# A change to a kernel

A Trainium2 kernel in raw Bass. Each change is traced through the code before it is run; then its result is given, and at the end why.

## The inputs

The reference program's inputs, by name, type and shape:

~~~text
x: float32 [3125, 64]
src: int32 [103125]
dst: int32 [103125]
edge_attr_3: float32 [103125, 3]
L0_gnn_W: float32 [64, 64]
L0_gnn_c: float32 [1]
L1_gnn_W: float32 [64]
L1_gnn_a: float32 [128]
L2_gnn_Wd1: float32 [3, 64]
L2_gnn_bd1: float32 [64]
L2_gnn_g1: float32 [64]
L2_gnn_b1: float32 [64]
L2_gnn_Wd2: float32 [64, 64]
L2_gnn_bd2: float32 [64]
L2_gnn_g2: float32 [64]
L2_gnn_b2: float32 [64]
L2_gnn_W1: float32 [64, 64]
L2_gnn_W2: float32 [64, 64]
L2_gnn_W3: float32 [64, 64]
L3_gnn_W1_l: float32 [64, 128]
L3_gnn_W1_r: float32 [64, 128]
L3_gnn_b1: float32 [128]
L3_gnn_W3_l: float32 [128, 64]
L3_gnn_W3_r: float32 [128, 64]
L3_gnn_b3: float32 [64]
~~~

## The kernel

This version passes the check below. Parts that the changes do not touch are left out, as marked.

~~~python
from contextlib import ExitStack
import concourse.bass as bass
import numpy as np
from concourse import mybir
P = 128
N = 3125
E = 103125
F = 64
NBK = -(-N // P)
NP = NBK * P
PADN = NP - 1
CT = 4
# ... lines 13 to 17 left out
BANK = 512
# ... lines 19 to 23 left out
AX = mybir.AxisListType
# ... lines 25 to 27 left out
I32 = mybir.dt.int32
# ... lines 29 to 34 left out
    def sb(name, shape, dt=F32):
        return ctx.enter_context(nc.sbuf_tensor(name, shape, dt))
    def ps(name, shape):
        return ctx.enter_context(nc.psum_tensor(name, shape, F32))
    def sem(name, pool_dma=False):
        if pool_dma:
            return nc.alloc_semaphore(name)
        used.append(ctx.enter_context(nc.semaphore(name)))
        return used[-1]
# ... lines 44 to 63 left out
        then = Count(dve, step)
        V, TS = nc.vector, nc.vector.tensor_scalar
# ... lines 66 to 95 left out
HI = NITEM // 2
def edge_tables(nc, d, k):
    with ExitStack() as ctx:
        sb, ps, sem = tools(nc, ctx)
# ... lines 100 to 129 left out
        tps = ctx.enter_context(nc.psum_tensor("tps", [P, 2, 4, BANK], F32))
        loaded = sem("ends_loaded")
# ... lines 132 to 138 left out
        ranged, started, spotted, based, placed, picked, unpicked, taken, listed, rows_ready = (
# ... lines 140 to 142 left out
        centred = sem("wd1_centred")
        w_turned = sem("wd1_turned")
        prods = sem("wd1_prods")
# ... lines 146 to 148 left out
        rooted = sem("form_root")
# ... lines 150 to 157 left out
        with nc.Block() as block:
# ... lines 159 to 176 left out
                nc.tensor.matmul(tps[:, 0, 0, 2:3], k["ones"][0:WPART, :], rng[0:WPART, 2:3], start=True,
                                 stop=True).then_inc(started, 1)
# ... lines 179 to 200 left out
                nc.tensor.matmul(tps[:, 1, 1, 0:10], k["ones"][0:F, :], prod[:, :], start=True,
                                 stop=True).then_inc(gram_ready, 1)
# ... lines 203 to 210 left out
            def _(dve):
# ... lines 212 to 263 left out
                both = [tps[:, j, 2:4, 0:HI] for j in range(2)]
# ... lines 265 to 353 left out
        _, _, sem = tools(nc, ctx)
# ... lines 355 to 393 left out
LN_EPS = 1e-5
# ... lines 395 to 401 left out
        self.eng, self.sem, self.n, self.at = eng, sem, 0, {}
# ... lines 403 to 415 left out
def spread(col, w=F):
    return col.unsqueeze(2).to_broadcast([P, NBK, w])
def turn_blocks(pe, nc, k, psum, nodes, width, last_sem):
    for b in range(NBK):
        last = nc.tensor.transpose(psum[0:width, b // 4, (b % 4) * P:(b % 4 + 1) * P], nodes[:, b, 0:width],
                                   k["ident"][:, :])
# ... lines 422 to 424 left out
        last = nc.tensor.transpose(psum[:, b // 7, (b % 7) * width:(b % 7 + 1) * width],
                                   cols[0:width, b * P:(b + 1) * P], k["ident"][0:width, 0:width])
    last.then_inc(last_sem, 1)
def norm_sq(nc, then, out, v, sq, name=None):
    then(nc.vector.tensor_tensor(sq[:, :, :], v, v, ALU.mult))
    then(nc.vector.tensor_reduce(out, sq[:, :, :], AX.X, ALU.add), name)
def limit_norm(nc, then, v, nrm, t, lim, c2=None):
# ... lines 432 to 445 left out
    then(nc.vector.scalar_tensor_tensor(out=out, in0=out, scalar=0.5, in1=small, op0=ALU.mult, op1=ALU.subtract))
# ... lines 447 to 449 left out
def layernorm_stats(nc, then, v, sq, m, var, name):
    then(nc.vector.tensor_reduce(m, v, AX.X, ALU.add))
    then(nc.vector.tensor_scalar(m, m, 1 / F, None, ALU.mult))
    then(nc.vector.tensor_tensor(v, v, spread(m), ALU.subtract))
    then(nc.vector.tensor_tensor(sq[:, :, :], v, v, ALU.mult))
    then(nc.vector.tensor_reduce(var, sq[:, :, :], AX.X, ALU.add))
    then(nc.vector.tensor_scalar(var, var, 1 / F, LN_EPS, ALU.mult, ALU.add), name)
def hyperbolic_nodes(nc, d, k):
    with ExitStack() as ctx:
        sb, ps, sem = tools(nc, ctx)
# ... lines 460 to 465 left out
        col = sb("n_col", [P, 14, NBK])
        ss, nr, t1, t2, th, pn, at, small, lnp, lnm, y, nu, by, lim = (col[:, i, :] for i in range(14))
        pt = ps("n_pt", [P, 7, BANK])
        loaded, dsem, asem = sem("l0_loaded"), sem("l0_dve"), sem("l0_act")
# ... lines 470 to 474 left out
        with nc.Block() as block:
# ... lines 476 to 559 left out
            def _(act):
                at_ = steps["dve"]
# ... lines 562 to 589 left out
            def _(pe):
                at_ = steps["dve"]
# ... lines 592 to 614 left out
    lo, hi = PARTS[part]
# ... lines 616 to 620 left out
    lo, hi = n, n + HALF + 1
# ... lines 622 to 637 left out
def pair_distances(nc, d, k):
    with ExitStack() as ctx:
        sb, ps, sem = tools(nc, ctx)
# ... lines 641 to 658 left out
        loaded, turned_stored = ([sem(f"pd_{x}{s}") for s in range(2)] for x in ("loaded", "turned_stored"))
        stored = [sem(f"pd_stored{s}") for s in range(3)]
        prods, clipped, raised, lowered, topped, root, joined, fixed, penned, leasted, turned, evacuated = (
            sem(f"pd_{x}") for x in ("prods", "clipped", "raised", "lowered", "topped", "root", "joined", "fixed",
                                     "penned", "leasted", "turned", "evacuated"))
# ... lines 664 to 682 left out
        with nc.Block() as block:
# ... lines 684 to 768 left out
                    nc.tensor.matmul(dn[:, g % 2, 0:w], k["ones"][:, :], dg[:, g % 2, 0:w],
                                     start=True, stop=True).then_inc(row, 1)
            @block.scalar
            def _(act):
# ... lines 773 to 784 left out
                def root_of(n):
                    act.wait_ge(root, 2 * n + 1)
                    nc.scalar.sqrt(m[:, n % 2, :], m[:, n % 2, :]).then_inc(root, 1)
# ... lines 788 to 800 left out
                nc.scalar.sqrt(topc[:, 0, :], topc[:, 0, :]).then_inc(top_rooted, 1)
# ... lines 802 to 807 left out
            def _(dve):
                V = nc.vector
                def clip(n, c):
                    at = 0
                    for part, lo, hi in own_pieces(n):
                        w = (hi - lo) * P
                        if part == c:
                            if n >= 2:
                                dve.wait_ge(joined, n - 1)
                            dve.wait_ge(prods, NS * n + (hi - 1) // 4 + 1)
# ... lines 818 to 823 left out
                def own(n):
# ... lines 825 to 868 left out
                for g, (lo, hi) in enumerate(FOURS):
                    dve.wait_ge(top_turned, g + 1)
                    V.tensor_reduce(topc[:, 0, lo:hi], tp[:, g % 2, 0:(hi - lo) * P].rearrange("p (b e) -> p b e", e=P),
                                    AX.X, ALU.min).then_inc(top_taken, 1)
# ... lines 873 to 886 left out
        last = nc.tensor.matmul(acc[0:rows, i, 0:w], k["zeros"][:, 0:rows], k["zeros"][:, 0:w],
                                start=True, stop=False, skip_group_check=True)
    return last
def near_sums(nc, d, k):
    with ExitStack() as ctx:
        sb, ps, sem = tools(nc, ctx)
# ... lines 893 to 897 left out
        logged, zed, exped, weighed, summed, done = (
            sem(f"ns_{x}") for x in ("logged", "zed", "exped", "weighed", "summed", "done"))
        with nc.Block() as block:
            @block.sync
            def _(sp):
                for n in range(NBK):
                    rows = slice(n * P, (n + 1) * P)
                    if n >= 4:
                        sp.wait_ge(summed, n - 3)
                    sp.dma_start(ring[:, n % 4, :], d["near"][rows, :]).then_inc(near_loaded[n % 4], 16)
                    if n >= 3:
                        sp.wait_ge(weighed, 2 * (n - 2))
                    sp.dma_start(cnt[:, n % 3, :], d["counts"][rows, :]).then_inc(cnt_loaded[n % 3], 16)
            @block.scalar
            def _(act):
# ... lines 913 to 916 left out
                def exponential(n, c):
                    here = ring[:, n % 4, columns(c)]
                    act.wait_ge(zed, 2 * n + c + 1)
                    nc.scalar.activation(here, here, ACT.Exp, scale=k["cc"][:, 4:5]).then_inc(exped, 1)
# ... lines 921 to 931 left out
            def _(dve):
                def less_top(n, c):
                    here = ring[:, n % 4, columns(c)]
                    dve.wait_ge(logged, 2 * n + c + 1)
                    nc.vector.tensor_tensor(here, here, k["toprow"][:, columns(c)], ALU.subtract).then_inc(zed, 1)
# ... lines 937 to 949 left out
            def _(pe):
                zero_sums(nc, k, acc, W65)
                for n in range(NBK):
# ... lines 953 to 958 left out
                    last.then_inc(summed, 1)
                nc.tensor.matmul(acc[0:1, 6, BANK - 1:BANK], k["zeros"][:, 0:1], k["zeros"][:, 0:1],
                                 start=False, stop=True, skip_group_check=True).then_inc(done, 1)
def add_weighed(nc, pe, h, s, acc, val, w_, weighed, val_ready, summed):
    pe.wait_ge(val_ready[s], h + 1)
    for c, (lo, hi) in enumerate(PARTS):
# ... lines 965 to 969 left out
        last.then_inc(summed[s], 1)
# ... lines 971 to 975 left out
def end_hyperbolic(nc, d, k):
    with ExitStack() as ctx:
        sb, ps, sem = tools(nc, ctx)
        v = sb("eh_v", [P, NBK, F])
        t = sb("eh_t", [P, NBK, F])
        col = sb("eh_col", [P, 7, NBK])
        den, ss, nr, t1, th, t2, zn = (col[:, i, :] for i in range(7))
        pb = ps("eh_pb", [P, 4, BANK])
        back, dsem, asem = sem("eh_back"), sem("eh_dve"), sem("eh_act")
# ... lines 985 to 987 left out
        with nc.Block() as block:
# ... lines 989 to 992 left out
            def _(dve):
# ... lines 994 to 996 left out
                def answered():
                    a[0] += 1
                    dve.wait_ge(asem, a[0])
                dve.wait_ge(back, 1)
                for g in range(4):
                    lo, hi = 7 * g, min(NBK, 7 * g + 7)
                    rows = pb[:, g, 0:(hi - lo) * W65].rearrange("p (b f) -> p b f", f=W65)
# ... lines 1004 to 1027 left out
            def _(act):
                at_ = steps["dve"]
                act.wait_ge(dsem, at_["elu"])
                nc.scalar.activation(t[:, :, :], t[:, :, :], ACT.Exp).then_inc(asem, 1)
                act.wait_ge(dsem, at_["z_sq"])
                nc.scalar.sqrt(nr, ss).then_inc(asem, 1)
                act.wait_ge(dsem, at_["zn"])
                nc.scalar.activation(th, zn, ACT.Tanh, scale=rc).then_inc(asem, 1)
                act.wait_ge(dsem, at_["var"])
                nc.scalar.sqrt(nr, t2).then_inc(asem, 1)
def take_edges(nc, d, k):
    with ExitStack() as ctx:
        sb, ps, sem = tools(nc, ctx)
# ... lines 1041 to 1045 left out
        copied, loaded, compared, reduced, summed, kept = (
            sem(f"te_{x}") for x in ("copied", "loaded", "compared", "reduced", "summed", "kept"))
        with nc.Block() as block:
            @block.sync
            def _(sp):
# ... lines 1051 to 1054 left out
                sp.dma_start(d["dst"][0:1].unsqueeze(0), d["dst_given"][0:1].unsqueeze(0)).then_inc(copied, 16)
# ... lines 1056 to 1061 left out
            def _(dve):
# ... lines 1063 to 1065 left out
                nc.vector.tensor_reduce(fall[:, :], falls[:, :], AX.X, ALU.add).then_inc(reduced, 1)
                dve.wait_ge(summed, 1)
                nc.vector.tensor_copy(k["unsorted"][:, :], fp[:, 0:1]).then_inc(kept, 1)
            @block.tensor
            def _(pe):
                pe.wait_ge(reduced, 1)
                nc.tensor.matmul(fp[:, 0:1], fall[:, :], k["ones"][:, 0:1], start=True, stop=True).then_inc(summed, 1)
def sort_edges(nc, d, k):
    with ExitStack() as ctx:
        sb, ps, sem = tools(nc, ctx)
# ... lines 1076 to 1085 left out
        before = sb("so_before", [P, P], F16)
# ... lines 1087 to 1092 left out
        loaded, made, masks_ready, step, shifted = (
            sem(f"so_{x}") for x in ("loaded", "made", "masks_ready", "step", "shifted"))
# ... lines 1095 to 1097 left out
        sent = sem("so_sent", pool_dma=True)
        accv = acc[:, :, :].rearrange("p a b -> p (a b)")[:, 0:NP]
        with nc.Block() as block:
# ... lines 1101 to 1159 left out
            def _(dve):
                falls = dve.value_load(k["unsorted"][0:1, 0:1], min_val=0, max_val=EP)
                with dve.If(falls > 0):
# ... lines 1163 to 1167 left out
                    with dve.Fori(0, NT) as t:
                        dve.wait_ge(used, t)
                        TS(hot[:, :], k["iota16"][:, :], dsh[:, bass.ds(t, 1)], None, ALU.is_equal).then_inc(hots, 1)
# ... lines 1171 to 1175 left out
                    first = then.n
                    with dve.Fori(0, NT) as t:
                        dve.wait_ge(used, t + NT)
                        TS(hot[:, :], k["iota16"][:, :], dsh[:, bass.ds(t, 1)], None, ALU.is_equal).then_inc(hots, 1)
# ... lines 1180 to 1183 left out
                        dve.wait_ge(step, 2 * t + first + 1)
                        V.tensor_reduce(place[:, bass.ds(t, 1)], tmp[:, :], AX.X, ALU.add).then_inc(step, 1)
                        dve.wait_ge(step, 2 * t + first + 2)
# ... lines 1187 to 1189 left out
                    first = then.n
                    with dve.Fori(0, NT) as t:
                        dve.wait_ge(sent, 80 * t)
                        one = bass.ds(t, 1)
# ... lines 1194 to 1199 left out
                        TS(pl[:, 1:2], place[:, one], 1.0, None, ALU.add).then_inc(shifted, 1)
# ... lines 1201 to 1206 left out
def counts(nc, d, k):
    with ExitStack() as ctx:
        sb, ps, sem = tools(nc, ctx)
# ... lines 1210 to 1228 left out
        with nc.Block() as block:
            @block.vector
            def _(dve):
# ... lines 1232 to 1239 left out
                with dve.Fori(0, NBATCH // RING) as h:
                    for s in range(RING):
# ... lines 1242 to 1246 left out
                        for i in range(BATCH):
                            TS(src_hot[:, s, i, 0:PART].unsqueeze(1), k["iota16"][:, 0:PART].unsqueeze(1),
                               k["col_key"][:, bass.ds(BATCH * b + i, 1)], None, ALU.is_equal).then_inc(hot, 1)
# ... lines 1250 to 1340 left out
def finish_norm(nc, act, dsem, at_, asem, nr, var):
    act.wait_ge(dsem, at_["var"])
    nc.scalar.sqrt(nr, var).then_inc(asem, 1)
def attention_rows(nc, d, k):
    with ExitStack() as ctx:
        sb, ps, sem = tools(nc, ctx)
# ... lines 1347 to 1354 left out
        loaded, dsem, turned, evac, prod = (sem(f"ar_{x}") for x in ("loaded", "dve", "turned", "evac", "prod"))
        steps = {}
        with nc.Block() as block:
            @block.sync
            def _(sp):
                sp.dma_start(wrow[:, :], d["W1"].unsqueeze(0).to_broadcast([P, F])).then_inc(loaded, 16)
                sp.dma_start(a2row[:, :], d["a1"][F:2 * F].unsqueeze(0).to_broadcast([P, F])).then_inc(loaded, 16)
                sp.dma_start(a1[:, :], d["a1"][0:F].unsqueeze(1)).then_inc(loaded, 16)
# ... lines 1363 to 1392 left out
def score_sums(nc, d, k):
    with ExitStack() as ctx:
        sb, ps, sem = tools(nc, ctx)
# ... lines 1396 to 1400 left out
        val_ready, summed = ([sem(f"ss_{x}{s}") for s in range(2)] for x in ("val_ready", "summed"))
        loaded, bent, exped, weighed = ([[sem(f"ss_{x}{s}_{c}") for c in range(2)] for s in range(2)]
                                        for x in ("loaded", "bent", "exped", "weighed"))
        waited = sem("ss_waited")
        done = sem("ss_done")
        with nc.Block() as block:
            @block.sync
            def _(sp):
                def load(h, s):
                    rows = bass.ds((2 * h + s) * P, P)
                    for c in range(2):
# ... lines 1412 to 1414 left out
                        sp.dma_start(cnt[:, s, cs], d["counts"][rows, cs]).then_inc(loaded[s][c], 16)
                over_blocks(sp, load)
            @block.gpsimd
            def _(pool):
                def body(h, s):
                    pool.wait_ge(summed[s], 2 * h)
# ... lines 1421 to 1424 left out
            def _(act):
                def bend(h, s):
# ... lines 1427 to 1429 left out
                    nc.scalar.activation(z[:, s, cs], k["toprow"][:, cs], ACT.Relu,
                                         bias=k["sdst"][:, 0, bass.ds(2 * h + s, 1)]).then_inc(bent[s][0], 1)
                def exp(h, s, c):
# ... lines 1433 to 1435 left out
                    nc.scalar.activation(z[:, s, cs], z[:, s, cs], ACT.Exp, scale=0.8,
                                         bias=k["sdst"][:, 1, bass.ds(2 * h + s, 1)]).then_inc(exped[s][c], 1)
# ... lines 1438 to 1449 left out
            def _(dve):
# ... lines 1451 to 1455 left out
                def weigh(h, s, c):
# ... lines 1457 to 1459 left out
                    dve.wait_ge(summed[s], 2 * h)
# ... lines 1461 to 1476 left out
def end_attention(nc, d, k):
    with ExitStack() as ctx:
        sb, ps, sem = tools(nc, ctx)
# ... lines 1480 to 1484 left out
        col = sb("ea_col", [P, 4, NBK])
        den, nr, t1, t2 = (col[:, i, :] for i in range(4))
        pb = ps("ea_pb", [P, 7, BANK])
        back, dsem, asem, loaded, turned, evac, prod, kept, stored = (
# ... lines 1489 to 1493 left out
        with nc.Block() as block:
# ... lines 1495 to 1502 left out
            def _(dve):
# ... lines 1504 to 1506 left out
                for g in range(4):
                    lo, hi = 7 * g, min(NBK, 7 * g + 7)
                    rows = pb[:, g, 0:(hi - lo) * W65].rearrange("p (b f) -> p b f", f=W65)
# ... lines 1510 to 1513 left out
                elu(nc, then, lambda: dve.wait_ge(asem, 1), v[:, :, :], t[:, :, :])
                then(nc.vector.tensor_tensor(x[:, :, :], x[:, :, :], v[:, :, :], ALU.add))
                layernorm_stats(nc, then, x[:, :, :], t, t1, t2, "var")
                dve.wait_ge(asem, 2)
# ... lines 1518 to 1520 left out
            def _(act):
                at_ = steps["dve"]
                act.wait_ge(dsem, at_["elu"])
                nc.scalar.activation(t[:, :, :], t[:, :, :], ACT.Exp).then_inc(asem, 1)
                finish_norm(nc, act, dsem, at_, asem, nr, t2)
# ... lines 1526 to 1557 left out
ROW = 2 * F
QT0, QT1 = 6, 7
assert 2 * (QT0 + QT1) == NBK + 1 and NCH >= 4 * NBK
def quarter(h, s):
    block = (h >> 1).with_bounds(min_val=0, max_val=NBK - 1) if not isinstance(h, int) else h >> 1
    first = (h & 1).with_bounds(min_val=0, max_val=1) if not isinstance(h, int) else h & 1
    n = (QT0, QT1)[s]
    return bass.ds(block * P, P), bass.ds(first * (2 * QT0 * P) + s * QT0 * P, n * P), n
def edge_softmax(nc, d, k):
    with ExitStack() as ctx:
        sb, ps, sem = tools(nc, ctx)
        idx = sb("es_idx", [P, 2, 2, CT], I32)
# ... lines 1570 to 1579 left out
        s0 = sb("es_s0", [P, 2, BANK])
        s1 = sb("es_s1", [P, 2, BANK])
        rows = sb("es_rows", [P, 2, CT, 2, ROW])
# ... lines 1583 to 1594 left out
        gathered = [sem(f"es_gathered{s}", pool_dma=True) for s in range(2)]
        one = ("turned2", "lg_ready", "v3_ready", "max_ready", "rise", "dec_in", "e_in",
               "dec_ready", "e_ready", "ev_ready", "s0_ready", "s1_ready", "rows_turned", "rows_out", "carry", "zeroed",
               "passed")
        (turned2, lg_ready, v3_ready, max_ready, rise, dec_in, e_in,
         dec_ready, e_ready, ev_ready, s0_ready, s1_ready, rows_turned, rows_out, carry, zeroed, passed) = (
             sem(f"es_{x}") for x in one)
# ... lines 1602 to 1610 left out
        lin_a, geld1, lin_b, sqd, var, lned, rstd, normed, geld2 = (
            sem(f"en_{x}") for x in ("lin_a", "geld1", "lin_b", "sqd", "var", "lned", "rstd", "normed", "geld2"))
# ... lines 1613 to 1620 left out
        with nc.Block() as block:
            @block.gpsimd
            def _(pool):
                def body(h, s):
# ... lines 1625 to 1627 left out
                    for t in range(CT):
                        for half in range(2):
                            pool.indirect_dma_start(
                                got[:, s, t, half * 2 * F:(half + 1) * 2 * F], None, d["w23"],
                                bass.IndirectOffsetOnAxis(ap=idx[:, s, half, t:t + 1], axis=0)).then_inc(gathered[s], 16)
# ... lines 1633 to 1637 left out
            def _(sp):
                def load_attr(h, s):
                    c = 2 * h + s
                    sp.dma_start(attr[:, s, :], d["attrs"][:, bass.ds(c * BANK, BANK)]).then_inc(a_loaded[s], 16)
                def load_penalty(h, s):
                    c = 2 * h + s
                    for half in range(2):
                        sp.dma_start(pen[half * F:(half + 1) * F, s, :],
                                     d["starts"][half:half + 1, bass.ds(c * BANK + 1, BANK)].to_broadcast([F, BANK]))\
# ... lines 1647 to 1660 left out
                def store_rows(h, s):
# ... lines 1662 to 1664 left out
                    for half in range(2):
                        r = (half * HT + c * CT) * P
                        sp.dma_start(d["rows"][bass.ds(r, CT * P), :].rearrange("(t p) w -> p t w", p=P),
                                     rows[:, s, :, half, :]).then_inc(stored[s], 16)
                def step(h, s, left):
# ... lines 1670 to 1679 left out
                    sp.dma_start(d["lg_plane"][:, bass.ds(c * BANK, BANK)], lg[:, s, :]).then_inc(tops_stored[s], 16)
                    sp.wait_ge(max_ready, c + 1)
                    sp.sem_inc(passed, 1)
                    sp.dma_start(d["top_plane"][:, bass.ds(c * BANK, BANK)], mx[:, s, 0:BANK])\
# ... lines 1684 to 1708 left out
            def _(pe):
                def turn_in(h, s):
                    c = 2 * h + s
                    pe.wait_ge(gathered[s], 16 * 2 * CT * (h + 1))
# ... lines 1713 to 1727 left out
                def turn_out(h, s, between):
# ... lines 1729 to 1731 left out
                    for t in range(CT):
# ... lines 1733 to 1737 left out
                        for i, x in enumerate((s0, s1)):
# ... lines 1739 to 1745 left out
                def linear_b(n, s, free):
                    pe.wait_ge(geld1, n + 1)
                    if free is not None:
                        pe.wait_ge(normed, free)
                    nc.tensor.matmul(pb[:, s, :], blk2[:, :], d1[:, :], start=True, stop=True).then_inc(lin_b, 1)
                def variance(n):
                    pe.wait_ge(sqd, n + 1)
                    pe.wait_ge(lned, n)
                    nc.tensor.matmul(pv[:, :], avg[:, :], sq[:, :], start=True, stop=True).then_inc(var, 1)
# ... lines 1755 to 1781 left out
            def _(dve):
                nc.vector.memset(mx[:, 1, BANK:BANK + 1], -BIG).then_inc(zeroed, 1)
                nc.vector.memset(s0[:, 1, BANK - 1:BANK], 0.0).then_inc(rows_turned, 2)
                nc.vector.memset(s1[:, 1, BANK - 1:BANK], 0.0).then_inc(rows_out, 1)
# ... lines 1786 to 1788 left out
                def indices(h, s):
                    for half in range(2):
                        nc.vector.tensor_copy(
                            idx[:, s, half, :],
                            k["src_idx"][:, bass.ds(half * HT + (2 * h + s) * CT, CT)]).then_inc(idx_ready[s], 1)
                def norm(n, s):
                    dve.wait_ge(rstd, n + 1)
                    nc.vector.scalar_tensor_tensor(out=dn[:, s, :], in0=pb[:, s, :], scalar=pc[:, 4:5], in1=rs[:, :],
                                                   op0=ALU.add, op1=ALU.mult).then_inc(normed, 1)
# ... lines 1798 to 1801 left out
                def step(h, s, left):
# ... lines 1803 to 1806 left out
                    dve.wait_ge(gathered[s], 16 * 2 * CT * h + 16 * 2 * CT)
                    dve.wait_ge(tops_stored[s], 32 * h)
                    nc.vector.tensor_tensor(lg[:, s, :], dn[:, s, :], w2p[:, :], ALU.subtract).then_inc(lg_ready, 1)
# ... lines 1810 to 1819 left out
                    nc.vector.tensor_tensor(dec[:, s, :], lg[:, s, :], mx[:, s, 0:BANK], ALU.subtract).then_inc(rise, 1)
# ... lines 1821 to 1829 left out
                    nc.vector.tensor_tensor_scan(s0[:, s, :], dec[:, s, :], e[:, s, :], s0[:, o, BANK - 1:BANK],
# ... lines 1831 to 1834 left out
                    nc.vector.tensor_tensor_scan(s1[:, s, :], dec[:, s, :], ev[:, s, :], s1[:, o, BANK - 1:BANK],
# ... lines 1836 to 1840 left out
            def _(act):
# ... lines 1842 to 1845 left out
                def square(n, s):
                    act.wait_ge(lin_b, n + 1)
                    nc.scalar.activation(sq[:, :], pb[:, s, :], ACT.Square, bias=pc[:, 4:5]).then_inc(sqd, 1)
                def root(n):
                    act.wait_ge(var, n + 1)
                    nc.scalar.activation(rs[:, :], pv[:, :], ACT.Ln, bias=eps[:, 0:1]).then_inc(lned, 1)
                    act.wait_ge(lned, n + 1)
                    nc.scalar.activation(rs[:, :], rs[:, :], ACT.Exp, scale=-0.5).then_inc(rstd, 1)
                def gelu2(n, s):
                    act.wait_ge(normed, n + 1)
# ... lines 1856 to 1859 left out
                def exps(h, s):
                    c = 2 * h + s
                    act.wait_ge(e_in, c + 1)
                    nc.scalar.activation(e[:, s, :], e[:, s, :], ACT.Exp).then_inc(e_ready, 1)
                    act.wait_ge(dec_in, c + 1)
                    nc.scalar.activation(dec[:, s, :], dec[:, s, :], ACT.Exp, scale=-1.0).then_inc(dec_ready, 1)
                def rows_to(h, s):
                    c = 2 * h + s
                    act.wait_ge(stored[s], 16 * 2 * h)
                    for j in range(2):
                        act.wait_ge(rows_turned, 2 * c + j + 1 + 2)
                        nc.scalar.copy(rows[:, s, 2 * j:2 * j + 2, :, :].rearrange("p t h w -> p (t h w)"), rp[:, :])\
                          .then_inc(rows_out, 1)
                def counts_to(h, s):
                    c = 2 * h + s
                    n = (QT0, QT1)[s]
                    act.wait_ge(c_turned, c + 1)
                    act.wait_ge(c_stored[s], 16 * h)
                    act.sem_inc(waited, 1)
                    nc.scalar.copy(cout[:, s, 0:n * P], cp[:, 0:n * P]).then_inc(c_copied, 1)
                def step(h, s, left):
                    c = 2 * h + s
                    if not (isinstance(c, int) and c == 0):
                        rows_to(h + s - 1, 1 - s)
                    exps(h, s)
                    if left >= 1:
                        counts_to(h, s)
                        root(c + 1)
                    if left >= 2:
                        square(c + 2, s)
                    if left >= 1:
                        gelu2(c + 1, 1 - s)
                    if left >= 3:
                        gelu1(c + 3)
                    if left >= 1:
                        log_and_exp()
                gelu1(0)
                square(0, 0)
                gelu1(1)
                log_and_exp()
                root(0)
                square(1, 1)
                gelu2(0, 0)
                gelu1(2)
# ... lines 1904 to 1934 stand in the diff
        steps = {}
        with nc.Block() as block:
            @block.sync
            def _(sp):
                sp.dma_start(mid[:, :], d["rows"][EP // 2 - 1:EP // 2, :].to_broadcast([P, ROW])).then_inc(loaded, 16)
                sp.dma_start(tops[:, 1:3], d["top_plane"][:, EP // 2 - 2:EP // 2]).then_inc(loaded, 16)
                sp.dma_start(lasts[:, 1:3], d["lg_plane"][:, EP // 2 - 2:EP // 2]).then_inc(loaded, 16)
            @block.vector
            def _(dve):
                then = Count(dve, dsem)
                steps["dve"] = then.at
                V, TT, TS = nc.vector, nc.vector.tensor_tensor, nc.vector.tensor_scalar
                dve.wait_ge(prods, 1)
                then(V.memset(zf[:, :], 0.0))
                then(V.tensor_copy(tot, pp[:, 1, 0:NBK]))
                then(V.tensor_tensor_scan(t1, tot, zf[:, :], 0.0, ALU.add, ALU.add))
                then(TT(t1, t1, tot, ALU.subtract))
                then(TT(cum, t1, pp[:, 0, 0:NBK], ALU.add))
                then(TS(last_, cum, -1.0, None, ALU.add))
                then(TS(idf, last_, 0.0, None, ALU.max))
                then(V.tensor_copy(idx[:, :], idf), "idx")
                then(TT(first, cum, deg[:, :], ALU.subtract))
                then(TS(has, deg[:, :], 1.0, None, ALU.min))
                then(TS(stra, first, MID, None, ALU.is_lt))
                then(TS(t2, last_, MID, None, ALU.is_ge))
# ... lines 1960 to 2012 stand in the diff
            @block.gpsimd
            def _(pool):
                nc.gpsimd.iota(planei[:, :], pattern=[[1, 1]], base=0, channel_multiplier=EP // 2).then_inc(iotad, 1)
# ... lines 2016 to 2036 stand in the diff
def over_fives(eng, body):
    with eng.Fori(0, NBK // FIVE) as h:
        for s in range(FIVE):
            body(h, s)
def ahead_fives(eng, ahead, body):
    ahead(0, 0)
    with eng.Fori(0, NBK // FIVE - 1) as h:
        for s in range(FIVE):
            ahead(h + (s + 1) // FIVE, (s + 1) % FIVE)
            body(h, s)
    for s in range(FIVE):
        if s + 1 < FIVE:
            ahead(NBK // FIVE - 1, s + 1)
        body(NBK // FIVE - 1, s)
def sum_neighbours(nc, d, k, tag, val, agg):
    with ExitStack() as ctx:
        sb, ps, sem = tools(nc, ctx)
        cnt = sb(f"{tag}_cnt", [P, FIVE, NP])
        ct = sb(f"{tag}_ct", [P, FIVE, NP])
        ct16 = sb(f"{tag}_ct16", [P, FIVE, NP], BF16)
        parts = sb(f"{tag}_parts", [P, NBK, 3, F], BF16)
        tp = ps(f"{tag}_tp", [P, 3, BANK])
        acc = ps(f"{tag}_acc", [P, FIVE, BANK])
        loaded, turned, copied, summed, taken = (
            [sem(f"{tag}_{x}{s}") for s in range(FIVE)] for x in ("loaded", "turned", "copied", "summed", "taken"))
        rest = agg
        split, two, opened = sem(f"{tag}_split"), sem(f"{tag}_two"), sem(f"{tag}_opened")
        NS = len(SPANS)
        def either(eng, program):
            many = eng.value_load(k["many"][0:1, 0:1], min_val=0, max_val=1)
            with eng.If(many < 1):
# ... lines 2068 to 2070 left out
        with nc.Block() as block:
            @block.scalar
            def _(act):
                def copies(small):
                    def load(h, s):
                        rows = bass.ds((FIVE * h + s) * P, P)
                        act.wait_ge((summed if small else turned)[s], (1 if small else NS) * h)
                        act.sem_inc(opened, 1)
                        act.dma_start((ct16 if small else cnt)[:, s, :],
                                      d["turned" if small else "counts"][rows, :]).then_inc(loaded[s], 16)
                    def copy(h, s):
                        act.wait_ge(summed[s], h)
                        for i, (a, w) in enumerate(SPANS):
# ... lines 2084 to 2098 left out
            def _(pe):
                def turn(h, s):
                    pe.wait_ge(loaded[s], 16 * h + 16)
                    for i, (a, w) in enumerate(SPANS):
# ... lines 2103 to 2112 left out
                def sums(small):
                    def add(h, s):
# ... lines 2115 to 2126 left out
                        last.then_inc(summed[s], 1)
# ... lines 2128 to 2134 left out
            def _(dve):
                V, TT = nc.vector, nc.vector.tensor_tensor
                def takes(small):
                    def take(h, s):
                        dve.wait_ge(summed[s], h + 1)
                        to = agg[:, bass.ds(FIVE * h + s, 1), :]
                        if not small:
                            V.tensor_copy(to, acc[:, s, 0:F].unsqueeze(1)).then_inc(taken[s], 1)
                            return
                        V.tensor_copy(to, acc[:, s, 2 * F:3 * F].unsqueeze(1)).then_inc(two, 1)
                        for q in (1, 0):
                            dve.wait_ge(two, 2 * (FIVE * h + s) + 2 - q)
                            TT(to, to, acc[:, s, q * F:(q + 1) * F].unsqueeze(1), ALU.add)\
                                .then_inc(two if q else taken[s], 1)
                    if small:
                        then = Count(dve, split)
                        then(V.tensor_copy(parts[:, :, 0, :], val[:, :, 0:F]))
                        then(TT(rest[:, :, :], val[:, :, 0:F], parts[:, :, 0, :], ALU.subtract))
                        then(V.tensor_copy(parts[:, :, 1, :], rest[:, :, :]))
                        then(TT(rest[:, :, :], rest[:, :, :], parts[:, :, 1, :], ALU.subtract))
# ... lines 2155 to 2157 left out
def sage_values(nc, d, k):
    with ExitStack() as ctx:
        sb, ps, sem = tools(nc, ctx)
# ... lines 2161 to 2165 left out
        with nc.Block() as block:
            @block.vector
            def _(dve):
# ... lines 2169 to 2173 left out
                then(V.tensor_reduce(most[:, :], high[:, :], AX.X, ALU.max), "most")
                then(TS(k["safe"][:, :, :], k["x"][:, :, :], BIG, -BIG, ALU.min, ALU.max))
                then(TS(k["inv_deg"][:, :], k["deg"][:, :], 1.0, None, ALU.max))
                then(V.reciprocal(k["inv_deg"][:, :], k["inv_deg"][:, :]))
                dve.wait_ge(turned, 1)
                then(V.tensor_reduce(high[0:1, 0:1], row[0:1, 0:P], AX.X, ALU.max))
# ... lines 2180 to 2185 left out
def sage_hidden(nc, d, k):
    with ExitStack() as ctx:
        sb, ps, sem = tools(nc, ctx)
# ... lines 2189 to 2192 left out
        w1 = sb("sh_w1", [2 * F, HID])
        w3 = sb("sh_w3", [HID, 2 * F])
        b1 = sb("sh_b1", [P, HID])
        col = sb("sh_col", [P, 2, NBK])
        ss, nr = (col[:, i, :] for i in range(2))
        pt = ps("sh_pt", [P, 7, BANK])
        loaded, dsem, asem, turned, evac, prod, kept = (
            sem(f"sh_{x}") for x in ("loaded", "dve", "act", "turned", "evac", "prod", "kept"))
        steps = {}
        with nc.Block() as block:
            @block.sync
            def _(sp):
                sp.dma_start(w1[0:F, :], d["W1_l"]).then_inc(loaded, 16)
                sp.dma_start(w1[F:2 * F, :], d["W1_r"]).then_inc(loaded, 16)
                sp.dma_start(w3[:, 0:F], d["W3_l"]).then_inc(loaded, 16)
                sp.dma_start(w3[:, F:2 * F], d["W3_r"]).then_inc(loaded, 16)
                sp.dma_start(b1[:, :], d["sb1"].unsqueeze(0).to_broadcast([P, HID])).then_inc(loaded, 16)
            @block.vector
            def _(dve):
                then = Count(dve, dsem)
                steps["dve"] = then.at
                then(nc.vector.tensor_tensor(mxn[:, :, 0:F], k["agg"][:, :, :], spread(k["inv_deg"][:, :]), ALU.mult))
# ... lines 2215 to 2217 left out
                for g in range(7):
                    lo, hi = 4 * g, min(NBK, 4 * g + 4)
                    then(nc.vector.tensor_tensor(
                        hid[:, lo:hi, :], pt[:, g, 0:(hi - lo) * HID].rearrange("p (b f) -> p b f", f=HID),
                        b1[:, :].unsqueeze(1).to_broadcast([P, hi - lo, HID]), ALU.add))
                then(nc.vector.tensor_tensor(sq[:, :, :], hid[:, :, :], hid[:, :, :], ALU.mult))
                then(nc.vector.tensor_reduce(ss, sq[:, :, :], AX.X, ALU.add), "sq")
                dve.wait_ge(asem, 1)
                then(nc.vector.tensor_scalar(nr, nr, 1e-12, None, ALU.max))
                then(nc.vector.reciprocal(nr, nr))
                then(nc.vector.tensor_tensor(hid[:, :, :], hid[:, :, :], spread(nr, HID), ALU.mult))
# ... lines 2229 to 2232 left out
            def _(act):
                at_ = steps["dve"]
                for r in range(2):
                    act.wait_ge(turned, r + 1)
                    for i, (a, w) in enumerate(SPANS):
                        last = nc.scalar.copy(cols[:, a:a + w], pt[:, i, 0:w])
                    last.then_inc(evac, 1)
                    if r == 0:
                        act.wait_ge(dsem, at_["sq"])
                        nc.scalar.sqrt(nr, ss).then_inc(asem, 1)
# ... lines 2243 to 2250 left out
            def _(pe):
                at_ = steps["dve"]
                pe.wait_ge(loaded, 80)
                for r, (rows, w, name) in enumerate(((mxn, w1, "mxn"), (hid, w3, "hid"))):
                    pe.wait_ge(dsem, at_[name])
                    turn_blocks(pe, nc, k, pt, rows, P, turned)
# ... lines 2257 to 2261 left out
def sage_out(nc, d, k):
    with ExitStack() as ctx:
        sb, ps, sem = tools(nc, ctx)
        b3 = sb("so_b3", [P, F])
        t = sb("so_t", [P, NBK, F])
        col = sb("so_col", [P, 3, NBK])
        nr, t1, t2 = (col[:, i, :] for i in range(3))
        loaded, dsem, asem, stored = (sem(f"so_{x}") for x in ("loaded", "dve", "act", "stored"))
# ... lines 2270 to 2272 left out
        with nc.Block() as block:
            @block.vector
            def _(dve):
# ... lines 2276 to 2278 left out
                then(TT(agg[:, :, :], agg[:, :, :], spread(k["inv_deg"][:, :]), ALU.mult))
                then(TT(agg[:, :, :], agg[:, :, :], k["hr"][:, :, :], ALU.add))
                dve.wait_ge(loaded, 16)
                then(TT(agg[:, :, :], agg[:, :, :], b3[:, :].unsqueeze(1).to_broadcast([P, NBK, F]), ALU.add))
                then(TT(x[:, :, :], x[:, :, :], agg[:, :, :], ALU.add))
                layernorm_stats(nc, then, x[:, :, :], t, t1, t2, "var")
                dve.wait_ge(asem, 1)
                then(nc.vector.reciprocal(t1, nr))
                then(TT(x[:, :, :], x[:, :, :], spread(t1), ALU.mult), "x")
            @block.scalar
            def _(act):
                finish_norm(nc, act, dsem, steps["dve"], asem, nr, t2)
            @block.sync
            def _(sp):
                sp.dma_start(b3[:, :], d["sb3"].unsqueeze(0).to_broadcast([P, F])).then_inc(loaded, 16)
# ... lines 2294 to 2298 left out
def graph_net_kernel(nc, d):
    for name, shape, dt in (("near", (NP, NP), F32),
# ... lines 2301 to 2303 left out
                            ("rows", (EP, ROW), F32), ("src", (EP,), I32), ("dst", (EP + 1,), I32),
# ... lines 2305 to 2309 left out
    with ExitStack() as ctx:
# ... lines 2311 to 2313 left out
        keep(ctx, ("ident", [P, P], F32), ("ones", [P, P], F32), ("upper", [P, P], F32), ("zeros", [P, BANK], F32),
             ("ones16", [P, 2], F16), ("is_pad", [P, NBK], F32), ("half_sel", [2, P], F32),
             ("win_first", [P, 4], F32),
             ("src_idx", [P, NT + 2 * CT], I32), ("deg", [P, NBK], F32), ("x", [P, NBK, F], F32), ("cc", [P, 5], F32),
# ... lines 2318 to 2382 left out
~~~

## The check

Each version is built for the chip and then run in the instruction-level simulator with its race detector on. The run must end, and the outputs must be finite and agree with the reference within bounds. A version can fail by a data race, a semaphore race, a deadlock, NaN or inf, wrong values, a read of memory that it has not written, or a refusal by the build. The simulator fills memory that was never written with NaN and refuses most reads of bytes that still belong to an earlier tile. The race detector takes semaphore waits and drains, with what follows from them, as order. Queue order serves between TensorE's matmuls and transposes, except in the row-tile case below; on another engine it does not order a compute instruction's write after an earlier compute instruction's read, whatever the distance. It also counts as data races, when nothing orders them, two engines on one PSUM bank and 32-partition quadrant, reads included; two matmuls from different row tiles of one tiling mode into one bank and quadrant; and two Pool instructions in which different Q7 cores both read or both write the same 16 partitions, the cores being counted from each operand's start partition. A wait on an engine's compute instruction covers its earlier compute instructions. Most reads of SBUF or PSUM bytes last written under another tensor's name are refused, padding included.

## Change 1, to the kernel above

~~~diff
--- before.py
+++ after.py
@@ -1904,31 +1904,35 @@
                 log_and_exp()
                 steps(act, step)
                 rows_to(NCH // 2, 0)
+LOTS = ((0, 6), (6, 12), (12, 18), (18, 22), (22, NBK))
 def end_edges(nc, d, k):
     with ExitStack() as ctx:
         sb, ps, sem = tools(nc, ctx)
-        col = sb("ee_col", [P, 10, NBK])
-        cum, last_, first, stra, has, idf, t1, t2, nr, tot = (col[:, i, :] for i in range(10))
+        col = sb("ee_col", [P, 13, NBK])
+        cum, last_, first, stra, has, idf, t1, t2, nr, tot, alone, mean, var = (col[:, i, :] for i in range(13))
         idx = sb("ee_idx", [P, NBK], I32)
         mid = sb("ee_mid", [P, ROW])
         r = sb("ee_r", [P, NBK, ROW])
-        l2 = sb("ee_l2", [P, NBK, F])
+        own = sb("ee_own", [P, ROW])
         a = sb("ee_a", [P, NBK, F])
-        b_ = sb("ee_b", [P, NBK, F])
-        m = sb("ee_m", [P, NBK, F])
+        one = sb("ee_one", [P, 6, F])
+        w1s, l2, sh, ex, den, num = (one[:, i, :] for i in range(6))
+        fac = sb("ee_fac", [P, 2, F])
         zf = sb("ee_zf", [P, NBK])
         planei = sb("ee_plane_i", [P, 1], I32)
         plane = sb("ee_plane", [P, 1])
-        there = sb("ee_there", [P, 1])
-        spot = sb("ee_spot", [P, 1], I32)
+        there = sb("ee_there", [P, 2])
+        spot = sb("ee_spot", [P, 2], I32)
         tops = sb("ee_tops", [P, 3])
         lasts = sb("ee_lasts", [P, 3])
         diag = sb("ee_diag", [P, 2, F])
         both = sb("ee_both", [P, 2, F])
-        pp = ps("ee_pp", [P, 4, BANK])
-        dsem, asem, loaded, prods, iotad, summed, spread_tops = (
-            sem(f"ee_{x}") for x in ("dve", "act", "loaded", "prods", "iotad", "summed", "spread_tops"))
-        gathered = sem("ee_gathered", pool_dma=True)
+        pp = ps("ee_pp", [P, 5, BANK])
+        dsem, asem, loaded, prods, iotad, summed, picked, spread_tops, squared, rooted = (
+            sem(f"ee_{x}") for x in ("dve", "act", "loaded", "prods", "iotad", "summed", "picked", "spread_tops",
+                                     "squared", "rooted"))
+        gathered = [sem(f"ee_gathered{g}", pool_dma=True) for g in range(len(LOTS))]
+        lot = [g for g, (lo, hi) in enumerate(LOTS) for _ in range(lo, hi)]
         top_got = sem("ee_top_got", pool_dma=True)
         x, w1, deg = k["x"], k["w1x"], k["deg"]
         MID = float(EP // 2)
@@ -1960,53 +1964,76 @@
                 then(TT(stra, stra, t2, ALU.mult))
                 then(TT(stra, stra, has, ALU.mult))
                 then(TT(t2, stra, last_, ALU.mult))
-                then(V.tensor_reduce(there[:, :], t2, AX.X, ALU.add), "there")
+                then(V.tensor_reduce(there[:, 0:1], t2, AX.X, ALU.add), "there")
+                then(TT(alone, has, stra, ALU.subtract))
                 dve.wait_ge(iotad, 1)
                 then(V.tensor_copy(plane[:, :], planei[:, :]))
                 dve.wait_ge(summed, 1)
-                then(TS(there[:, :], pp[:, 2, 0:1], -MID, 0.0, ALU.add, ALU.max))
-                then(TT(plane[:, :], plane[:, :], there[:, :], ALU.add))
-                then(V.tensor_copy(spot[:, :], plane[:, :]), "spot")
+                then(V.tensor_copy(spot[:, 1:2], pp[:, 2, 0:1]))
+                then(TS(there[:, 1:2], pp[:, 2, 0:1], -MID, 0.0, ALU.add, ALU.max))
+                then(TT(plane[:, :], plane[:, :], there[:, 1:2], ALU.add))
+                then(V.tensor_copy(spot[:, 0:1], plane[:, :]), "spot")
+                then(TT(a[:, :, :], w1[:, :, :], spread(stra), ALU.mult), "picks")
                 dve.wait_ge(loaded, 48)
-                dve.wait_ge(top_got, 32)
+                dve.wait_ge(top_got, 48)
                 then(TT(tops[:, :], tops[:, :], lasts[:, :], ALU.max))
                 then(TS(diag[:, 0, :], k["ident"][:, F:2 * F], tops[:, 0:1], None, ALU.mult))
                 then(TS(diag[:, 1, :], k["ident"][:, 0:F], tops[:, 2:3], None, ALU.mult), "diag")
+                dve.wait_ge(picked, 1)
+                then(V.tensor_copy(w1s, pp[:, 4, 0:F]))
                 dve.wait_ge(spread_tops, 1)
                 then(V.tensor_copy(both[:, :, :].rearrange("p a f -> p (a f)"), pp[:, 3, 0:2 * F]))
-                m1, m2 = (both[:, i, :].unsqueeze(1).to_broadcast([P, NBK, F]) for i in range(2))
-                then(TT(l2[:, :, :], w1[:, :, :], m2, ALU.add))
-                then(TT(a[:, :, :], w1[:, :, :], m1, ALU.add))
-                then(TT(l2[:, :, :], l2[:, :, :], a[:, :, :], ALU.subtract))
-                then(TS(a[:, :, :], l2[:, :, :], 0.0, -1.0, ALU.max, ALU.mult))
-                then(TS(b_[:, :, :], l2[:, :, :], 0.0, None, ALU.min))
-                then(TT(a[:, :, :], a[:, :, :], spread(stra), ALU.mult), "shifts")
-                dve.wait_ge(gathered, 16 * NBK)
-                s0, s1 = (r[:, :, i * F:(i + 1) * F] for i in range(2))
-                z0, z1 = (mid[:, i * F:(i + 1) * F].unsqueeze(1).to_broadcast([P, NBK, F]) for i in range(2))
-                dve.wait_ge(asem, 2)
-                then(TT(b_[:, :, :], b_[:, :, :], spread(stra), ALU.mult))
-                then(TT(m[:, :, :], s0, a[:, :, :], ALU.mult))
-                then(TT(l2[:, :, :], b_[:, :, :], z0, ALU.mult))
-                then(TT(m[:, :, :], m[:, :, :], l2[:, :, :], ALU.add))
-                then(V.reciprocal(m[:, :, :], m[:, :, :]))
-                then(TT(m[:, :, :], m[:, :, :], spread(has), ALU.mult))
-                then(TT(a[:, :, :], a[:, :, :], s1, ALU.mult))
-                then(TT(b_[:, :, :], b_[:, :, :], z1, ALU.mult))
-                then(TT(a[:, :, :], a[:, :, :], b_[:, :, :], ALU.add))
-                then(TT(a[:, :, :], a[:, :, :], m[:, :, :], ALU.mult))
+                then(TT(l2, w1s, both[:, 1, :], ALU.add))
+                then(TT(sh, w1s, both[:, 0, :], ALU.add))
+                then(TT(l2, l2, sh, ALU.subtract))
+                then(TS(fac[:, 0, :], l2, 0.0, -1.0, ALU.max, ALU.mult))
+                then(TS(fac[:, 1, :], l2, 0.0, None, ALU.min), "shifts")
+                dve.wait_ge(asem, 1)
+                then(TT(den, own[:, 0:F], fac[:, 0, :], ALU.mult))
+                then(TT(ex, mid[:, 0:F], fac[:, 1, :], ALU.mult))
+                then(TT(den, den, ex, ALU.add))
+                then(V.reciprocal(den, den))
+                then(TT(num, own[:, F:2 * F], fac[:, 0, :], ALU.mult))
+                then(TT(ex, mid[:, F:2 * F], fac[:, 1, :], ALU.mult))
+                then(TT(num, num, ex, ALU.add))
+                then(TT(num, num, den, ALU.mult))
+                then(TT(a[:, :, :], spread(stra), num.unsqueeze(1).to_broadcast([P, NBK, F]), ALU.mult))
                 then(TT(x[:, :, :], x[:, :, :], a[:, :, :], ALU.add))
-                layernorm_stats(nc, then, x[:, :, :], a, t1, t2, "var")
-                dve.wait_ge(asem, 3)
-                then(V.reciprocal(t1, nr))
-                then(TT(x[:, :, :], x[:, :, :], spread(t1), ALU.mult))
+                def wide(col_, lo, hi):
+                    return col_[:, lo:hi].unsqueeze(2).to_broadcast([P, hi - lo, F])
+                def normed(g):
+                    lo, hi = LOTS[g]
+                    dve.wait_ge(rooted, g + 1)
+                    then(V.reciprocal(t1[:, lo:hi], nr[:, lo:hi]))
+                    then(TT(x[:, lo:hi, :], x[:, lo:hi, :], wide(t1, lo, hi), ALU.mult))
+                for g, (lo, hi) in enumerate(LOTS):
+                    s0, s1 = (r[:, lo:hi, i * F:(i + 1) * F] for i in range(2))
+                    xs, as_ = x[:, lo:hi, :], a[:, lo:hi, :]
+                    dve.wait_ge(gathered[g], 16 * (hi - lo))
+                    then(V.reciprocal(as_, s0))
+                    then(TT(as_, as_, wide(alone, lo, hi), ALU.mult))
+                    then(TT(as_, as_, s1, ALU.mult))
+                    then(TT(xs, xs, as_, ALU.add))
+                    then(V.tensor_reduce(mean[:, lo:hi], xs, AX.X, ALU.add))
+                    then(TS(mean[:, lo:hi], mean[:, lo:hi], 1 / F, None, ALU.mult))
+                    then(TT(xs, xs, wide(mean, lo, hi), ALU.subtract), f"centred{g}")
+                    if g >= 1:
+                        normed(g - 1)
+                    dve.wait_ge(squared, g + 1)
+                    then(V.tensor_reduce(var[:, lo:hi], as_, AX.X, ALU.add))
+                    then(TS(var[:, lo:hi], var[:, lo:hi], 1 / F, LN_EPS, ALU.mult, ALU.add), f"var{g}")
+                normed(len(LOTS) - 1)
             @block.tensor
             def _(pe):
                 at_ = steps["dve"]
                 nc.tensor.matmul(pp[:, 0, 0:NBK], k["upper"][:, :], deg[:, :], start=True, stop=True)
                 nc.tensor.matmul(pp[:, 1, 0:NBK], k["ones"][:, :], deg[:, :], start=True, stop=True).then_inc(prods, 1)
                 pe.wait_ge(dsem, at_["there"])
-                nc.tensor.matmul(pp[:, 2, 0:1], k["ones"][:, :], there[:, :], start=True, stop=True).then_inc(summed, 1)
+                nc.tensor.matmul(pp[:, 2, 0:1], k["ones"][:, :], there[:, 0:1], start=True, stop=True).then_inc(summed, 1)
+                pe.wait_ge(dsem, at_["picks"])
+                for b in range(NBK):
+                    last = nc.tensor.matmul(pp[:, 4, 0:F], k["ones"][:, :], a[:, b, :], start=b == 0, stop=b == NBK - 1)
+                last.then_inc(picked, 1)
                 pe.wait_ge(dsem, at_["diag"])
                 nc.tensor.matmul(pp[:, 3, 0:2 * F], k["ones"][:, :], diag[:, :, :].rearrange("p a f -> p (a f)"),
                                  start=True, stop=True).then_inc(spread_tops, 1)
@@ -2016,21 +2043,25 @@
                 pool.wait_ge(dsem, steps["dve"]["idx"])
                 for b in range(NBK):
                     pool.indirect_dma_start(r[:, b, :], None, d["rows"],
-                                            bass.IndirectOffsetOnAxis(ap=idx[:, b:b + 1], axis=0)).then_inc(gathered, 16)
+                                            bass.IndirectOffsetOnAxis(ap=idx[:, b:b + 1], axis=0)).then_inc(gathered[lot[b]], 16)
                     if b == 4:
                         pool.wait_ge(dsem, steps["dve"]["spot"])
                         for got_, plane_ in ((tops, "top_plane"), (lasts, "lg_plane")):
                             pool.indirect_dma_start(got_[:, 0:1], None,
                                                     d[plane_].rearrange("p (e o) -> (p e) o", o=1),
                                                     bass.IndirectOffsetOnAxis(ap=spot[:, 0:1], axis=0)).then_inc(top_got, 16)
+                        pool.indirect_dma_start(own[:, :], None, d["rows"],
+                                                bass.IndirectOffsetOnAxis(ap=spot[:, 1:2], axis=0)).then_inc(top_got, 16)
             @block.scalar
             def _(act):
                 at_ = steps["dve"]
                 act.wait_ge(dsem, at_["shifts"])
-                nc.scalar.activation(a[:, :, :], a[:, :, :], ACT.Exp).then_inc(asem, 1)
-                nc.scalar.activation(b_[:, :, :], b_[:, :, :], ACT.Exp).then_inc(asem, 1)
-                act.wait_ge(dsem, at_["var"])
-                nc.scalar.sqrt(nr, t2).then_inc(asem, 1)
+                nc.scalar.activation(fac[:, :, :], fac[:, :, :], ACT.Exp).then_inc(asem, 1)
+                for g, (lo, hi) in enumerate(LOTS):
+                    act.wait_ge(dsem, at_[f"centred{g}"])
+                    nc.scalar.activation(a[:, lo:hi, :], x[:, lo:hi, :], ACT.Square).then_inc(squared, 1)
+                    act.wait_ge(dsem, at_[f"var{g}"])
+                    nc.scalar.sqrt(nr[:, lo:hi], var[:, lo:hi]).then_inc(rooted, 1)
 HID = 2 * F
 FIVE = 5
 assert NBK % FIVE == 0
~~~

### Trace

1. Hunks in order.
- Setup: new `LOTS`. `col` grows from 10 to 13 rows (`alone`, `mean`, `var`). `l2`, `b_`, `m` as `[P, NBK, F]` go. `own`, `one` (six rows) and `fac` come. `there` and `spot` get two columns, `pp` gets 5 banks. Semaphores `picked`, `squared`, `rooted` are added, and `gathered` becomes five.
- Vector: the straddling node is worked out on one row, and the other nodes are combined and normalised lot by lot.
- Tensor: 25 accumulating matmuls into bank 4, with the `there` operand narrowed to column 0.
- Pool: the gather semaphore is chosen by lot, and a third spot gather fills `own`.
- Scalar: one Exp over `fac`, then Square and sqrt per lot.

2. Space and names. Three tensors of 25*64*4 = 6400 bytes leave, 19200 in all. New are `own` 512, `one` 1536, `fac` 512, `col` +300 and a few bytes in `there` and `spot`, so SBUF use falls. PSUM here is five banks of 2 KiB. The Trainium skill's PSUM page gives eight per partition, and other phases take seven in one tensor (`n_pt`). `gathered` takes four more semaphores from `alloc_semaphore`, which the printed helper does not register with the context. The total cannot be formed, but the hardware has 256.

3. Lots. The widths are 6, 6, 6, 4, 3 = 25. `lot` has 25 entries: lot[0]=0, lot[5]=0, lot[6]=1, lot[17]=2, lot[18]=3, lot[22]=4, lot[24]=4. `gathered[0]` receives 6*16 = 96 and the vector side waits `16 * (hi - lo)` = 96. `gathered[3]` gets 64 and `gathered[4]` gets 48, both equal to their waits. Each wait is for the full count, so a partly landed DMA cannot satisfy it.

4. Spot and own. `there[:, 0:1]` is written with name "there". The matmul waits for that and writes bank 2; the vector side waits `summed` 1. `spot[:, 1:2]` is a copy of the sum of `stra * last_`. Can more than one node contribute? `stra` needs first < MID, last >= MID and `has`, so at most one edge range does, and the value is its last edge index, or 0 with none. Both are rows inside `rows`. `spot[:, 0:1]` is written after it and named "spot", so Pool's wait covers both columns. `there[:, 1:2]` shares no byte with the matmul's operand.

5. `top_got`: the loop over two planes gives 32 and the `own` gather 16, total 48, matching `dve.wait_ge(top_got, 48)`. Every partition of `own` gets 128 values, the width of `ROW`. `mid`, `tops[:, 1:3]` and `lasts[:, 1:3]` bring `loaded` to 48. `own` is first read well after both waits.

6. Does a cycle form? Vector reaches "there" after `prods`; tensor then gives `summed`; vector reaches "spot" and "picks". Pool issues b=0..4, waits for "spot", issues the three gathers and goes on. Tensor waits "picks", gives `picked`, waits "diag". Vector needs only `loaded` and `top_got` before "diag", then `picked`, then `spread_tops`. Nothing waits on something behind itself.

7. `picks`. `a = w1 * spread(stra)` is zero but for one node. The tensor loop sums `a[:, b, :]`, start at b=0, stop at b=24, so each partition of bank 4 holds that node's `w1` row. A NaN in a padded node's `w1` would now spread, where previously it stayed in its own node. `k["w1x"]`'s writer is left out. The old code read all its columns too, as here, so no unwritten read is newly introduced, and nothing printed shows a non-finite value. Bank 4 is read only after `picked`; while it is read tensor may write bank 3, a different bank. The next vector write of `a` comes after `picked`, which closes the write after the matmuls' reads.

8. Straddler arithmetic. Before: a = exp(-max(l2,0)), b = exp(min(l2,0)), m = 1/(s0*a + z0*b), result (a*s1 + b*z1)*m. Now `fac[:, 0, :]` and `fac[:, 1, :]` hold the same exponents, `own` is s0|s1 of the node's last row and `mid` is z0|z1. `den` and `num` match term by term. With no straddler, row 0 has a positive sum, so `num` is finite and multiplying by zero leaves x alone. `m1` was `both[:, 0]` and `m2` `both[:, 1]`; `l2` uses 1, `sh` uses 0: kept. Shapes `[P, F]` agree, and `num.unsqueeze(1)` broadcasts to `[P, NBK, F]`.

9. Exp handshake. Scalar waits "shifts", which follows both `fac` writes, and increments `asem` once; vector waits 1. No later wait on `asem` remains, so the removed waits for 2 and 3 leave nothing behind.

10. Other nodes. `alone = has - stra` is 1 for a node with edges that does not straddle, otherwise 0. The lot computes `1/s0 * alone * s1`. The old factors were a=1, b=0 there, so the value was s1/s0 with `has`: equal. For degree 0, `idf` is clamped to at least 0 and the row read has positive s0; 0 times finite is 0. For the straddler `alone` is 0, and its part was already added before the lots.

11. Lot loop by hand. g=0: vector waits 96, writes `a[:, 0:6]`, adds to x, takes the mean, centres ("centred0"), then waits `squared` 1. Scalar waits "centred0", squares x lot 0 into a lot 0, increments, then waits "var0". Vector reduces a lot 0, writes `var[:, 0:6]`; scalar takes the root, `rooted` 1. g=1: vector centres lot 1, then `normed(0)` waits `rooted` 1, which needs only "var0", already issued. It scales x lot 0 while scalar may read x lot 1: disjoint bytes. g=3 is lots 18 to 22 with `normed(2)` waiting 3. g=4: `normed(3)` waits 4, then `squared` 5, "var4", and finally `normed(4)` waits 5. Scalar supplies exactly five of each.

12. Hazards in that loop. Does scalar overwrite `a` while vector still reads it? The last vector read of lot g's `a` is the add into `xs`, earlier than "centred{g}", and a wait on an instruction covers its earlier ones. Vector's later write of x lot g follows `rooted` g+1, behind the Square's read on scalar and after `squared` g+1 was waited. `nr`, `var`, `t1`, `mean` are touched in disjoint column ranges. Vector to vector order rests on `Count`, whose body is partly left out; all new vector instructions go through `then`, including those in `normed`.

13. Trace-time names. `steps["dve"]` is filled in the vector body before tensor, Pool and scalar read it. "picks", "diag", "shifts", "centred0..4" and "var0..4" are all set. The variance has 1/F and LN_EPS, the root is inverted, and x scaled, as in the layer norm before.

14. Operand legality: Pool touches only SBUF and DRAM; vector reads at most one PSUM input per instruction; the bank 4 output is 64 fp32 columns. The float-to-int copy from PSUM writes SBUF.

15. Weighing. No fault was found. The riskiest new access is the scalar Square writing `a[:, lo:hi, :]` over a buffer shared with vector and the matmuls. It is closed by `act.wait_ge(dsem, at_[f"centred{g}"])` together with `dve.wait_ge(picked, 1)`. What is left is non-finite padded `w1` and the semaphore supply, neither shown by printed lines. The version is expected to pass.

Verdict before the run: it passes the check (chance of passing: 87 in 100).

### Result

The version passed the check.

## Why change 1 passed

A near version failed with a semaphore race:

~~~text
SemaphoreRace: DVE (I-7217) waits for semaphore $160 ee_gathered >= 96, which can be met by Pool (I-7406) (incremented it to 96) and also by Pool (I-7463) (incremented it to 400): on hardware the wait may pass after either.
~~~

From that version to this one:

~~~diff
--- before.py
+++ after.py
@@ -1932,5 +1932,6 @@
             sem(f"ee_{x}") for x in ("dve", "act", "loaded", "prods", "iotad", "summed", "picked", "spread_tops",
                                      "squared", "rooted"))
-        gathered = sem("ee_gathered", pool_dma=True)
+        gathered = [sem(f"ee_gathered{g}", pool_dma=True) for g in range(len(LOTS))]
+        lot = [g for g, (lo, hi) in enumerate(LOTS) for _ in range(lo, hi)]
         top_got = sem("ee_top_got", pool_dma=True)
         x, w1, deg = k["x"], k["w1x"], k["deg"]
@@ -2009,5 +2010,5 @@
                     s0, s1 = (r[:, lo:hi, i * F:(i + 1) * F] for i in range(2))
                     xs, as_ = x[:, lo:hi, :], a[:, lo:hi, :]
-                    dve.wait_ge(gathered, 16 * hi)
+                    dve.wait_ge(gathered[g], 16 * (hi - lo))
                     then(V.reciprocal(as_, s0))
                     then(TT(as_, as_, wide(alone, lo, hi), ALU.mult))
@@ -2015,5 +2016,5 @@
                     then(TT(xs, xs, as_, ALU.add))
                     then(V.tensor_reduce(mean[:, lo:hi], xs, AX.X, ALU.add))
-                    then(TS(mean[:, lo:hi], mean[:, lo:hi], 1.0 / F, None, ALU.mult))
+                    then(TS(mean[:, lo:hi], mean[:, lo:hi], 1 / F, None, ALU.mult))
                     then(TT(xs, xs, wide(mean, lo, hi), ALU.subtract), f"centred{g}")
                     if g >= 1:
@@ -2021,5 +2022,5 @@
                     dve.wait_ge(squared, g + 1)
                     then(V.tensor_reduce(var[:, lo:hi], as_, AX.X, ALU.add))
-                    then(TS(var[:, lo:hi], var[:, lo:hi], 1.0 / F, 1e-5, ALU.mult, ALU.add), f"var{g}")
+                    then(TS(var[:, lo:hi], var[:, lo:hi], 1 / F, LN_EPS, ALU.mult, ALU.add), f"var{g}")
                 normed(len(LOTS) - 1)
             @block.tensor
@@ -2043,5 +2044,5 @@
                 for b in range(NBK):
                     pool.indirect_dma_start(r[:, b, :], None, d["rows"],
-                                            bass.IndirectOffsetOnAxis(ap=idx[:, b:b + 1], axis=0)).then_inc(gathered, 16)
+                                            bass.IndirectOffsetOnAxis(ap=idx[:, b:b + 1], axis=0)).then_inc(gathered[lot[b]], 16)
                     if b == 4:
                         pool.wait_ge(dsem, steps["dve"]["spot"])
~~~

The gathers are where the new lot loop could most easily have broken. Pool issues 25 indirect DMAs, each adding 16, and Vector starts lot 0 before the last lots need to have landed.

In the near version all 25 raised one `gathered`, and lot 0 waited with `dve.wait_ge(gathered, 16 * hi)`, that is 96. The message says this wait can be met by the increment to 96 and also by the one to 400, which is 25 * 16. The DMA page supplies the reason: the engines finish independently, so later transfers' early increments can fill the count while an earlier one has not landed. It asks for one semaphore per in-flight slot. On a chip, `V.reciprocal(as_, s0)` could then read rows of `r` still missing (not run).

Here each lot has its own semaphore, chosen by `gathered[lot[b]]`, and `dve.wait_ge(gathered[g], 16 * (hi - lo))` asks for 96, 96, 96, 64 and 48. Each is the total its semaphore ever receives, so only all of that lot's gathers can meet it. The kernel before the change used one semaphore safely because it waited once, for `16 * NBK` = 400, also the total. `top_got` keeps that form: three gathers, wait 48.

The trace in hindsight. The forecast was right. Step 3 decided it: it matched each lot's count to its wait and noted that "a partly landed DMA cannot satisfy it". It did not say that a shared count would fail.

Step 12 is false where it says "The last vector read of lot g's `a` is the add into `xs`". The last is `V.tensor_reduce(var[:, lo:hi], as_, AX.X, ALU.add)`, which comes after the Square and is ordered by `dve.wait_ge(squared, g + 1)`.

Steps 8 and 10 guessed that the rows read hold positive sums, step 7 left the writer of `w1x` open, and step 12 leaned on the partly left-out `Count`. The pass settles these for the tested inputs, and the semaphore supply for this build.

To carry over. When one wait for all of a batch of in-flight DMAs is split into waits for parts of it, check that each wait counts every increment to its semaphore except those ordered after the wait or after the increments it counts; a semaphore for each part, waited for its full total, does this.
